# Four graph-network layers over radix-sorted edges with segment scans

A Trainium2 kernel in raw Bass, and a series of changes to it. Each change is traced through the code, then its result is given.

The kernel sorts the edges by source and by destination with two radix passes each: DVE builds one-hot rows, PE counts and ranks them in PSUM, and Pool scatters the payload to DRAM by indirect DMA. Four layers follow, in which Pool gathers node rows, DVE applies layer norms and segment scans, and Pool scatters the results. Most loops run `TURNS` = 14 turns over two buffers `b`, with `C` = 14 edge columns per chunk. Scan results cross partitions through `carries`, which uses PE transposes into `carry_ps`. Semaphores order the engines, and for each buffer a scatter semaphore that counts 16 per DMA tells DVE and ACT when `row_c[b]` and `put[b]` may be rewritten.

## The inputs

The reference program's inputs, by name, type and shape:

~~~text
x: float32 [100000, 32]
src: int32 [50000]
dst: int32 [50000]
edge_attr_16: float32 [50000, 16]
edge_weight: float32 [50000]
L1_gnn_w: float32 [4, 32, 32]
L1_gnn_fc_w: float32 [1, 64]
L1_gnn_fc_b: float32 [1]
L1_gnn_bias: float32 [32]
L2_gnn_W1: float32 [80, 56]
L2_gnn_b1: float32 [56]
L2_gnn_W2: float32 [56, 32]
L2_gnn_b2: float32 [32]
~~~

## The kernel

This version passes the check below. Parts that the changes do not touch are left out, as marked.

~~~python
from contextlib import ExitStack
import numpy as np
import concourse.bass as bass
from concourse import mybir
ALU = mybir.AluOpType
ACT = mybir.ActivationFunctionType
AX = mybir.AxisListType
F32 = mybir.dt.float32
F16 = mybir.dt.float16
I32 = mybir.dt.int32
P = 128
N = 100000
E = 50000
F = 32
H = 4
A = 16
MID = 56
C = 14
T = 392
CHUNKS = T // C
TURNS = CHUNKS // 2
EP = P * T
ROWS = 784
NP = P * ROWS
NC = ROWS // CHUNKS
LOW = 256
HIGH = 391
PADKEY = (HIGH - 1) * LOW + LOW - 1
RW = 36
WS, WD = 3, 2 + A
CAT = 2 * F + A + 1
BIG = 1.5e38
SKIP = 200000.0
assert T % (2 * C) == 0 and EP >= E and NP >= N and PADKEY >= N and (2 * C) % 4 == 0
def build_gnn(nc, x, src, dst, attr, ew, w, fc_w, fc_b, bias, W1, b1, W2, b2, out):
    mid_table = [nc.dram_tensor(f"mid_table{k}", (EP, W), F32).ap() for k, W in enumerate((WS, WD))]
    edge_table = [nc.dram_tensor(f"edge_table{k}", (EP, W), F32).ap() for k, W in enumerate((WS, WD))]
    x1_table = nc.dram_tensor("x1_table", (NP, F), F32).ap()
    x2_table = nc.dram_tensor("x2_table", (NP, RW), F32).ap()
    x3_table = nc.dram_tensor("x3_table", (NP, F), F32).ap()
    h1_table = nc.dram_tensor("h1_table", (P, T * F), F32).ap()
    with ExitStack() as ctx:
        def sb(name, shape, dt=F32):
            return ctx.enter_context(nc.sbuf_tensor(name, shape, dt))
        def sem(name):
            return ctx.enter_context(nc.semaphore(name))
        def sems(name, n=2):
            return [sem(f"{name}{i}") for i in range(n)]
        digits_row = sb("digits_row", [P, T], F16)
# ... lines 50 to 61 left out
        X = sb("X", [P, T, F])
        SEG = sb("SEG", [P, T + 1, F])
        PAY = [SEG[:, :, :].rearrange("p t f -> p (t f)")[:, 0:T * W].rearrange("p (t w) -> p t w", w=W)
# ... lines 65 to 100 left out
        sqr = sb("sqr", [P, NC, F])
        ha = sb("ha", [P, C, F])
        hb = sb("hb", [P, C, F])
        a_dst_flat = a_dst[:, :, :].rearrange("p h t -> p (h t)")
        a_src_flat = a_src[:, :, :].rearrange("p h t -> p (h t)")
        cat = a_dst_flat[:, 0:C * CAT].rearrange("p (c k) -> p c k", k=CAT)
        catT = a_src_flat[:, 0:4 * P]
        hid = a_src_flat[0:MID, 4 * P:8 * P]
        hidT = a_src_flat[0:MID + 1, 8 * P:12 * P]
        node_in_all = sb("node_in", [P, 2, NC * RW])
        node_in = [node_in_all[:, b, :].rearrange("p (r w) -> p r w", w=RW) for b in range(2)]
        prod = node_in_all[:, :, :].rearrange("p b n -> p (b n)")[:, 0:C * H * F]\
            .rearrange("p (c h f) -> p c h f", h=H, f=F)
        node_out = [sb(f"node_out{b}", [P, NC, F]) for b in range(2)]
        w_all = X[:, 0:P, :]
        w_prod = X[:, P:2 * P, :]
        fcw_sb = sb("fcw_sb", [P, 2 * F])
        edge_prev = sb("edge_prev", [P, 1])
        edge_next = sb("edge_next", [P, 1])
        ends = sb("ends", [P, 2, F])
        endsT = sb("endsT", [F, 2, P])
        carryT = sb("carryT", [F, P + 1])
        carry = sb("carry", [P, F])
        hist_ps = ctx.enter_context(nc.psum_tensor("hist_ps", [P, 512], F32))
        count_ps = [ctx.enter_context(nc.psum_tensor(f"count_ps{b}", [P, 512], F32)) for b in range(2)]
        turn_ps = [ctx.enter_context(nc.psum_tensor(f"turn_ps{b}", [P, 512], F32)) for b in range(2)]
        y_ps = ctx.enter_context(nc.psum_tensor("y_ps", [P, 512], F32))
        hid_ps = ctx.enter_context(nc.psum_tensor("hid_ps", [P, 512], F32))
        carry_ps = ctx.enter_context(nc.psum_tensor("carry_ps", [P, 512], F32))
        turns = {e: sem(f"turns_{e}") for e in ("dve", "act", "pool", "sp", "pe")}
        dve_chain = sem("dve_chain")
        consts_iota, consts_load, consts_dve = sem("consts_iota"), sem("consts_load"), sem("consts_dve")
        edges_in = sem("edges_in")
        attr_copied = sem("attr_copied")
        hist_hot, hist_free, hist_done, base_ready = sem("hist_hot"), sem("hist_free"), sem("hist_done"), sem("base_ready")
        rank_hot, rank_free, rank_ready, rank_read, rank_done = (
            sem("rank_hot"), sem("rank_free"), sem("rank_ready"), sem("rank_read"), sem("rank_done"))
        rows_ready, pay_ready = sems("rows_ready"), sems("pay_ready")
        sort_scatter = [sems(f"sort_scatter{n}_") for n in range(4)]
        pass_written, pass_loaded, pay_free, pay_made = sem("pass_written"), sem("pass_loaded"), sem("pay_free"), sem("pay_made")
        ends_ready, ends_turned, carry_ready, carry_turned = (
# ... lines 142 to 144 left out
        gathers = {n: sems(f"gather_{n}_") for n in ("l0", "l1", "l2", "l3")}
        scatters = {n: sems(f"scatter_{n}_") for n in ("l0", "l1", "l2", "l3")}
        put_ready = sems("put_ready")
        layer_done = sem("layer_done")
        layer_start = sem("layer_start")
        init_in, init_out, init_padded = sems("init_in"), sems("init_out"), sems("init_padded")
        tables_ready = sem("tables_ready")
        h1_ready, h1_stored, h1_loaded, h1_used = sems("h1_ready"), sems("h1_stored"), sems("h1_loaded"), sems("h1_used")
        h1_all = sem("h1_all")
        e_ready, p_ready = sem("e_ready"), sem("p_ready")
        q_ready, q_free, y_ready, y_used = sem("q_ready"), sem("q_free"), sem("y_ready"), sem("y_used")
        turned, copied = sem("turned"), sem("copied")
        attr_loaded, attr_used = sems("attr_loaded"), sems("attr_used")
        cat_ready, cat_used, hid_ready, hid_copied, hid_act, v_ready = (
            sem("cat_ready"), sem("cat_used"), sem("hid_ready"), sem("hid_copied"), sem("hid_act"), sem("v_ready"))
        node_loaded, node_used, node_ready, node_stored = (
            sems("node_loaded"), sems("node_used"), sems("node_ready"), sems("node_stored"))
        nodes_done = sem("nodes_done")
        staging_set = sem("staging_set")
        def take(eng, s, n=1):
            eng.wait_ge(s, n)
            eng.sem_inc(s, -n)
        def landed(eng, name, s, value):
            eng.wait_ge(s, value)
            eng.sem_inc(turns[name], 1)
        block = ctx.enter_context(nc.Block())
        GROUPS = [(0, 4), (4, 8), (8, 12), (12, 14)]
        @block.gpsimd
        def _(pool):
            nc.gpsimd.iota(digits_row[:, :], [[1, T]], base=0, channel_multiplier=0,
                           allow_small_or_imprecise_dtypes=True)
            nc.gpsimd.memset(ident[:, :], 0.0)
            nc.gpsimd.memset(before[:, :], 1.0)
            nc.gpsimd.memset(rest[:, :], 1.0)
            nc.gpsimd.memset(ones16[:, :], 1.0)
            nc.gpsimd.memset(first_row[:, :], 1.0)
            pool.drain().then_inc(consts_iota, 1)
            pool.wait_ge(consts_iota, 1)
            nc.gpsimd.affine_select(out=ident[:, :], in_=ident[:, :], compare_op=ALU.not_equal, fill=1.0,
                                    base=0, pattern=[[-1, P]], channel_multiplier=1).then_inc(consts_iota, 1)
            nc.gpsimd.affine_select(out=before[:, :], in_=before[:, :], compare_op=ALU.is_ge, fill=0.0,
                                    base=-1, pattern=[[1, P]], channel_multiplier=-1).then_inc(consts_iota, 1)
            nc.gpsimd.affine_select(out=rest[:, :], in_=rest[:, :], compare_op=ALU.is_ge, fill=0.0,
                                    base=0, pattern=[[-1, P]], channel_multiplier=1).then_inc(consts_iota, 1)
            nc.gpsimd.affine_select(out=first_row[:, :], in_=first_row[:, :], compare_op=ALU.is_ge, fill=0.0,
                                    base=0, pattern=[[0, P]], channel_multiplier=-1).then_inc(consts_iota, 1)
            pool.wait_ge(staging_set, 1)
            def gather(b, way, table, width, s):
                for j in range(C):
                    pool.indirect_dma_start(
                        got[b][:, way, j * width:(j + 1) * width], None, table,
                        bass.IndirectOffsetOnAxis(ap=row_c[b][:, way, j:j + 1], axis=0),
                        bounds_check=N - 1, oob_is_err=False).then_inc(s, 16)
            def scatter(b, table, data, width, s, bound):
                for j in range(C):
                    pool.indirect_dma_start(
                        table, bass.IndirectOffsetOnAxis(ap=row_c[b][:, 1, j:j + 1], axis=0),
                        data[:, j * width:(j + 1) * width], None,
                        bounds_check=bound, oob_is_err=False).then_inc(s, 16)
            for k, W in enumerate((WS, WD)):
                for n in range(2):
                    with pool.Fori(0, TURNS) as i:
                        for b in range(2):
                            take(pool, rows_ready[b])
                            take(pool, pay_ready[b])
                            scatter(b, (mid_table, edge_table)[n][k],
                                    put[b][:, :], W,
                                    sort_scatter[2 * k + n][b], EP - 1)
                    for b in range(2):
                        pool.wait_ge(sort_scatter[2 * k + n][b], 16 * C * TURNS)
                    pool.sem_inc(pass_written, 1)
            for layer, (table, width, ways, target, wide) in enumerate((
                    (x, F, 2, x1_table, F), (x1_table, F, 1, x2_table, RW),
                    (x2_table, RW, 2, x3_table, F), (x3_table, F, 1, out, F))):
                name = f"l{layer}"
                with pool.Fori(0, TURNS) as i:
                    for b in range(2):
                        take(pool, rows_ready[b])
                        for way in range(ways):
                            gather(b, way, table, width, gathers[name][b])
                if layer == 0:
                    pool.wait_ge(tables_ready, 1)
                if layer == 2:
                    pool.wait_ge(nodes_done, 1)
                with pool.Fori(0, TURNS) as i:
                    for b in range(2):
                        take(pool, put_ready[b])
                        scatter(b, target, put[b][:, :], wide, scatters[name][b], N - 1)
                for b in range(2):
                    pool.wait_ge(scatters[name][b], 16 * C * TURNS)
                pool.sem_inc(layer_done, 1)
        @block.sync
        def _(sp):
            sp.dma_start(key_i[:, :], src.rearrange("(p t) -> p t", t=T)).then_inc(edges_in, 16)
            sp.dma_start(ew_sb[:, :], ew.rearrange("(p t) -> p t", t=T)).then_inc(edges_in, 16)
            sp.dma_start(src_row[0][:, :], dst.rearrange("(p t) -> p t", t=T)).then_inc(edges_in, 16)
            sp.dma_start(w_all.rearrange("p t f -> p (t f)"),
                         w.rearrange("h f o -> (h f o)").rearrange("(a n) -> a n", a=1)
                         .to_broadcast([P, H * F * F])).then_inc(consts_load, 16)
            sp.dma_start(fcw_sb[:, :], fc_w.to_broadcast([P, 2 * F])).then_inc(consts_load, 16)
            sp.dma_start(fcb_sb[:, :], fc_b.rearrange("(a n) -> a n", a=1).to_broadcast([P, 1])).then_inc(consts_load, 16)
            sp.dma_start(bias_sb[:, :], bias.rearrange("(a n) -> a n", a=1).to_broadcast([P, F])).then_inc(consts_load, 16)
            sp.dma_start(w_stack[:, :], w.rearrange("h f o -> (h f) o")).then_inc(consts_load, 16)
            sp.dma_start(W1_sb[0:CAT - 1, :], W1).then_inc(consts_load, 16)
            sp.dma_start(W1_sb[CAT - 1:CAT, :], b1.rearrange("(a n) -> a n", a=1)).then_inc(consts_load, 16)
            sp.dma_start(W2_sb[0:MID, :], W2).then_inc(consts_load, 16)
            sp.dma_start(W2_sb[MID:MID + 1, :], b2.rearrange("(a n) -> a n", a=1)).then_inc(consts_load, 16)
# ... lines 252 to 265 left out
            sp.sem_inc(tables_ready, 1)
            for k, W in enumerate((WS, WD)):
                if k == 1:
                    sp.wait_ge(pay_free, 1)
# ... lines 270 to 272 left out
                for n in range(2):
# ... lines 274 to 277 left out
                    if n == 1:
                        tv = rows.rearrange("(p t) w -> p t w", t=T)
                        sp.dma_start(edge_prev[1:P, :], tv[0:P - 1, T - 1, k:k + 1],
                                     allow_slow_non_contiguous=True).then_inc(pass_loaded, 16)
                        sp.dma_start(edge_next[0:P - 1, :], tv[1:P, 0, k:k + 1],
                                     allow_slow_non_contiguous=True).then_inc(pass_loaded, 16)
            h1v = h1_table.rearrange("p (c n) -> p c n", c=CHUNKS)
            with sp.Fori(0, TURNS) as i:
# ... lines 286 to 305 left out
        def _(act):
            act.wait_ge(staging_set, 1)
            for b in range(2):
                act.sem_inc(node_used[b], 1)
            with act.Fori(0, TURNS) as i:
                for b in range(2):
                    take(act, init_in[b], 16)
                    nc.scalar.activation(node_in[b][:, :, 0:F], node_out[b][:, :, :], ACT.Copy).then_inc(init_padded[b], 1)
                    take(act, init_out[b], 32)
                    act.sem_inc(node_used[b], 1)
            for k, W in enumerate((WS, WD)):
                if k == 1:
                    act.wait_ge(edges_in, 16 * 6)
                    nc.scalar.activation(PAY[1][:, :, 2:WD], scan_in.rearrange("p (t a) -> p t a", a=A),
                                         ACT.Copy).then_inc(attr_copied, 1)
                for n in range(2):
                    take(act, pay_made)
                    with act.Fori(0, TURNS) as i:
                        for b in range(2):
                            landed(act, "act", sort_scatter[2 * k + n][b], i * (16 * C))
                            pc = put[b][:, 0:C * W].rearrange("p (c w) -> p c w", w=W)
                            nc.scalar.activation(pc, PAY[k][:, bass.ts(i * 2 + b, C), :], ACT.Copy).then_inc(pay_ready[b], 1)
            def root(n, m=1):
                for _ in range(m):
                    take(act, var_ready)
                    nc.scalar.activation(std[:, 0:n], var[:, 0:n], ACT.Sqrt).then_inc(std_ready, 1)
            with act.Fori(0, TURNS) as i:
                root(C, 4)
            with act.Fori(0, TURNS) as i:
                root(C, 2)
            with act.Fori(0, TURNS) as i:
                root(C, 2)
            take(act, e_ready)
            nc.scalar.activation(a_dst[:, :, :], a_dst[:, :, :], ACT.Exp).then_inc(p_ready, 1)
            with act.Fori(0, TURNS) as i:
                for b in range(2):
                    for g, (j0, j1) in enumerate(GROUPS):
                        take(act, turned)
                        nc.scalar.activation(catT[:, 0:(j1 - j0) * P], turn_ps[g % 2][:, 0:(j1 - j0) * P],
                                             ACT.Copy).then_inc(copied, 1)
            x3v = x3_table.rearrange("(p r) f -> p r f", p=P)
            ov = out.rearrange("(p r) f -> p r f", p=P)
            with act.Fori(0, TURNS) as i:
                for b in range(2):
                    root(C)
                    root(C)
                    root(C)
                    for g, (j0, j1) in enumerate(GROUPS):
                        n = (j1 - j0) * P
                        take(act, turned)
                        nc.scalar.activation(catT[0:CAT, 0:n], turn_ps[g % 2][0:CAT, 0:n], ACT.Copy).then_inc(copied, 1)
                        take(act, hid_ready)
                        nc.scalar.activation(hid[:, 0:n], hid_ps[0:MID, 0:n], ACT.Copy).then_inc(hid_copied, 1)
                    root(NC)
                    c = i * 2 + b
                    take(act, node_ready[b])
                    act.dma_start(x3v[:, bass.ts(c, NC), :], node_out[b][:, :, :]).then_inc(node_stored[b], 16)
                    act.dma_start(ov[:, bass.ts(c, NC), :], node_out[b][:, :, :]).then_inc(node_stored[b], 16)
            for b in range(2):
                take(act, node_stored[b], 32)
            act.sem_inc(nodes_done, 1)
            with act.Fori(0, TURNS) as i:
                root(C, 2)
            with act.Fori(0, TURNS) as i:
                root(C, 2)
            with act.Fori(0, TURNS) as i:
                root(C, 2)
        @block.tensor
        def _(pe):
            pe.wait_ge(consts_iota, 5)
            pe.wait_ge(consts_dve, 1)
            pe.wait_ge(consts_load, 16 * 9)
            def turn_ends():
                take(pe, ends_ready)
                nc.tensor.transpose(carry_ps[0:F, 0:P], ends[:, 0, :], ident[:, :])
                nc.tensor.transpose(carry_ps[0:F, P:2 * P], ends[:, 1, :], ident[:, :]).then_inc(ends_turned, 1)
                take(pe, carry_ready)
                nc.tensor.transpose(carry_ps[:, 256:256 + F], carryT[:, 0:P], ident[0:F, 0:F]).then_inc(carry_turned, 1)
            for k in range(2):
                for n, R in enumerate((LOW, HIGH)):
                    take(pe, hist_hot)
                    nc.tensor.matmul(hist_ps[:, 0:R], ones16[:, :], onehot[3][:, 0:R], start=True, stop=True)\
                        .then_inc(hist_free, 4)
                    with pe.Fori(0, TURNS) as i:
                        for j in range(2 * C):
                            pe.wait_ge(hist_hot, j + 1)
                            nc.tensor.matmul(hist_ps[:, 0:R], ones16[:, :], onehot[j % 4][:, 0:R],
                                             start=False, stop=True, skip_group_check=True).then_inc(hist_free, 1)
                        pe.sem_inc(hist_hot, -2 * C)
                    take(pe, base_ready)
                    for q in range(2):
                        nc.tensor.matmul(count_ps[q][:, 0:R], first_row[:, :], base[:, 0:R], start=True, stop=True,
                                         skip_group_check=True)
                    with pe.Fori(0, TURNS) as i:
                        for j in range(2 * C):
                            pe.wait_ge(rank_hot, j + 1)
                            nc.tensor.matmul(count_ps[j % 2][:, 0:R], before[:, :], onehot[j % 4][:, 0:R],
                                             start=False, stop=True, skip_group_check=True).then_inc(rank_ready, 1)
                            pe.wait_ge(rank_read, j + 1)
                            nc.tensor.matmul(count_ps[1 - j % 2][:, 0:R], rest[:, :], onehot[(j - 1) % 4][:, 0:R],
                                             start=False, stop=True, skip_group_check=True).then_inc(rank_free, 1)
                            nc.tensor.matmul(count_ps[1 - j % 2][:, 0:R], ones16[:, :], onehot[j % 4][:, 0:R],
                                             start=False, stop=True, skip_group_check=True).then_inc(rank_done, 1)
                        pe.sem_inc(rank_hot, -2 * C)
                        pe.sem_inc(rank_read, -2 * C)
# ... lines 411 to 414 left out
            with pe.Fori(0, TURNS) as i:
                for b in range(2):
                    take(pe, q_ready)
                    for g, (j0, j1) in enumerate(GROUPS):
                        for j in range(j0, j1):
                            t = nc.tensor.transpose(turn_ps[g % 2][:, (j - j0) * P:(j - j0 + 1) * P],
# ... lines 421 to 425 left out
                        for j in range(j0, j1):
                            t = nc.tensor.matmul(y_ps[:, j * F:(j + 1) * F], catT[:, (j - j0) * P:(j - j0 + 1) * P],
                                                 w_stack[:, :], start=True, stop=True, skip_group_check=True)
                        t.then_inc(q_free, 1)
                        if g == 3:
# ... lines 431 to 436 left out
            with pe.Fori(0, TURNS) as i:
                for b in range(2):
                    take(pe, cat_ready)
                    for g, (j0, j1) in enumerate(GROUPS):
                        n = (j1 - j0) * P
                        for j in range(j0, j1):
# ... lines 443 to 445 left out
                        take(pe, copied)
                        nc.tensor.matmul(hid_ps[0:MID, 0:n], W1_sb[:, :], catT[0:CAT, 0:n], start=True, stop=True,
                                         skip_group_check=True).then_inc(hid_ready, 1)
                        take(pe, hid_act)
                        if g == 0:
                            take(pe, y_used)
                        for j in range(j0, j1):
                            t = nc.tensor.matmul(y_ps[:, j * F:(j + 1) * F], hidT[:, (j - j0) * P:(j - j0 + 1) * P],
                                                 W2_sb[:, :], start=True, stop=True, skip_group_check=True)
                        t.then_inc(v_ready, 1)
                    pe.wait_ge(v_ready, 4)
# ... lines 457 to 461 left out
        def _(dve):
            v = nc.vector
            chain = [0]
            def link(ins):
                chain[0] += 1
                ins.then_inc(dve_chain, 1)
                dve.wait_ge(dve_chain, chain[0])
            def chain_end():
                if chain[0]:
                    dve.sem_inc(dve_chain, -chain[0])
                chain[0] = 0
            def per_row(a, n, f=F):
                return a.unsqueeze(2).to_broadcast([P, n, f])
            def per_feature(a, n, f=F):
                return a.unsqueeze(1).to_broadcast([P, n, f])
            def layernorm_relu(src_ap, dst_ap, n):
                link(v.tensor_reduce(sums[:, 0:n], src_ap, AX.X, ALU.add))
                link(v.tensor_scalar(sums[:, 0:n], sums[:, 0:n], 1.0 / F, None, ALU.mult))
                link(v.tensor_tensor(cen[:, 0:n, :], src_ap, per_row(sums[:, 0:n], n), ALU.subtract))
                link(v.tensor_tensor(sqr[:, 0:n, :], cen[:, 0:n, :], cen[:, 0:n, :], ALU.mult))
                link(v.tensor_reduce(var[:, 0:n], sqr[:, 0:n, :], AX.X, ALU.add))
                link(v.tensor_scalar(var[:, 0:n], var[:, 0:n], 1.0 / F, 1e-5, ALU.mult, ALU.add))
                root(n)
                link(v.tensor_tensor(cen[:, 0:n, :], cen[:, 0:n, :], per_row(std[:, 0:n], n), ALU.mult))
                link(v.tensor_scalar(dst_ap, cen[:, 0:n, :], 0.0, None, ALU.max))
            def root(n):
                dve.sem_inc(var_ready, 1)
                take(dve, std_ready)
                link(v.reciprocal(std[:, 0:n], std[:, 0:n]))
# ... lines 491 to 507 left out
            chain_end()
            def carries(op, values, factors, f, back=False):
                neutral = 0.0 if op == ALU.add else -BIG
                link(v.tensor_copy(ends[:, 0, 0:f], values))
                link(v.tensor_copy(ends[:, 1, 0:f], factors.to_broadcast([P, f])))
                dve.sem_inc(ends_ready, 1)
                take(dve, ends_turned)
                link(v.tensor_copy(endsT[:, :, :], carry_ps[0:F, 0:2 * P].rearrange("f (a p) -> f a p", a=2)))
                if op == ALU.max:
                    link(v.tensor_scalar(endsT[:, 1, :], endsT[:, 1, :], -1.0, BIG, ALU.add, ALU.mult))
                op0 = ALU.mult if op == ALU.add else ALU.add
                link(v.memset(carryT[:, :], neutral))
# ... lines 520 to 527 left out
            for k, W in enumerate((WS, WD)):
# ... lines 529 to 538 left out
                for n, R in enumerate((LOW, HIGH)):
# ... lines 540 to 551 left out
                    with dve.Fori(0, TURNS) as i:
                        for b in range(2):
                            link(v.tensor_scalar(digit_c[:, :], digit[:, bass.ts(i * 2 + b, C)], 1.0, None, ALU.mult))
                            for j in range(C):
                                g = b * C + j
                                dve.wait_ge(hist_free, g + 1)
                                v.tensor_scalar(onehot[g % 4][:, 0:R], digits_row[:, 0:R], digit_c[:, j:j + 1], None,
                                                ALU.is_equal).then_inc(hist_hot, 1)
                            v.drain()
                        dve.sem_inc(hist_free, -2 * C)
                        chain_end()
                    take(dve, hist_free, 4)
                    link(v.tensor_copy(hist_sb[:, 0:R], hist_ps[:, 0:R]))
                    link(v.tensor_tensor_scan(base[:, 0:R], onesT[:, 0:R], hist_sb[:, 0:R], 0.0, ALU.mult, ALU.add))
# ... lines 566 to 570 left out
                    chain_end()
                    with dve.Fori(0, TURNS) as i:
                        for b in range(2):
                            link(v.tensor_scalar(digit_c[:, :], digit[:, bass.ts(i * 2 + b, C)], 1.0, None, ALU.mult))
                            def make_hot(j):
                                g = b * C + j
                                dve.wait_ge(rank_free, g + 1)
                                v.tensor_scalar(onehot[g % 4][:, 0:R], digits_row[:, 0:R], digit_c[:, j:j + 1], None,
                                                ALU.is_equal).then_inc(rank_hot, 1)
                            make_hot(0)
                            for j in range(C):
                                g = b * C + j
                                if j + 1 < C:
                                    make_hot(j + 1)
                                dve.wait_ge(rank_ready, g + 1)
                                v.tensor_tensor_reduce((junk, hist_sb)[g % 2][:, 0:R], count_ps[g % 2][:, 0:R], onehot[g % 4][:, 0:R],
                                                       1.0, 0.0, ALU.mult, ALU.add, rank_c[:, j:j + 1]).then_inc(rank_read, 1)
                            landed(dve, "dve", sort_scatter[2 * k + n][b], i * (16 * C))
                            v.drain()
                            if n == 0:
                                link(v.tensor_copy(int_c[:, 0, :], rank_c[:, :]))
                                link(v.tensor_scalar(int_c[:, 1, :], int_c[:, 0, :], 7, None, ALU.logical_shift_right))
                                link(v.tensor_scalar(int_c[:, 0, :], int_c[:, 0, :], P - 1, None, ALU.bitwise_and))
                                link(v.tensor_copy(flt_c[:, :, :], int_c[:, :, :]))
                                link(v.scalar_tensor_tensor(out=rank_c[:, :], in0=flt_c[:, 0, :], scalar=float(T),
                                                            in1=flt_c[:, 1, :], op0=ALU.mult, op1=ALU.add))
                            v.tensor_copy(row_c[b][:, 1, :], rank_c[:, :]).then_inc(rows_ready[b], 1)
                        dve.sem_inc(rank_free, -2 * C)
                        dve.sem_inc(rank_ready, -2 * C)
                        chain_end()
                    take(dve, rank_free, 3)
                    take(dve, rank_done, T)
                    take(dve, rank_read)
                dve.wait_ge(pass_loaded, 16 * (4 + 4 * k))
                S, D = PAY[k][:, :, 0], PAY[k][:, :, 1]
# ... lines 606 to 628 left out
            def scan_chunk(c, data, factors, neutral_op, op):
                for f in range(F):
                    ins = v.tensor_tensor_scan(SEG[:, bass.ds(c * C + 1, C), f], factors, data[:, :, f],
                                               SEG[:, bass.ds(c * C, 1), f], neutral_op, op)
                link(ins)
            def give_rows(b, c, sides):
                for way, rows in sides:
                    link(v.tensor_copy(row_c[b][:, way, :], rows[:, bass.ts(c, C)]))
                dve.sem_inc(rows_ready[b], 1)
            def passed(name, b, i, ways):
                landed(dve, "dve", gathers[name][b], (i + 1) * (16 * C * ways))
            def rows_of(b, way, width=F):
                return got[b][:, way, 0:C * width].rearrange("p (c w) -> p c w", w=width)
            def heads_dot(side, h_ap, dst_ap):
                link(v.tensor_tensor(prod[:, :, :, :],
                                     h_ap.unsqueeze(2).to_broadcast([P, C, H, F]),
                                     u_heads[:, side, :, :].unsqueeze(1).to_broadcast([P, C, H, F]), ALU.mult))
                link(v.tensor_reduce(dst_ap, prod[:, :, :, :].rearrange("p c h f -> p h c f"), AX.X, ALU.add))
# ... lines 647 to 649 left out
                    for way, rows in sides:
                        link(v.tensor_copy(row_c[b][:, way, :], rows[:, b * C:(b + 1) * C]))
                    dve.sem_inc(rows_ready[b], 1)
                chain_end()
                with dve.Fori(0, TURNS - 1) as i:
                    for b in range(2):
                        passed(name, b, i, ways)
                        body(b, i)
                        give_rows(b, i * 2 + b + 2, sides)
                    chain_end()
                for b in range(2):
                    passed(name, b, TURNS - 1, ways)
                    body(b, TURNS - 1)
                chain_end()
            def scatter_loop(name, k, body):
                with dve.Fori(0, TURNS) as i:
                    for b in range(2):
                        landed(dve, "dve", scatters[name][b], i * (16 * C))
                        link(v.tensor_copy(row_c[b][:, 1, :], out_row[k][:, bass.ts(i * 2 + b, C)]))
                        body(b, i * 2 + b)
                        dve.sem_inc(put_ready[b], 1)
                    chain_end()
            def neutral_column(value):
                link(v.memset(SEG[:, 0, :], value))
            def with_carry(c, k, dst_ap):
                link(v.tensor_tensor(dst_ap, per_row(whole[k][:, bass.ts(c, C)], C), per_feature(carry[:, :], C), ALU.mult))
                link(v.tensor_tensor(dst_ap, dst_ap, SEG[:, bass.ds(c * C + 1, C), :], ALU.add))
            def l0_gathered(b, i):
                c = i * 2 + b
                layernorm_relu(rows_of(b, 0), ha[:, :, :], C)
                layernorm_relu(rows_of(b, 1), hb[:, :, :], C)
                link(v.tensor_tensor(X[:, bass.ts(c, C), :], rows_of(b, 1), per_row(onesT[:, 0:C], C), ALU.mult))
                link(v.tensor_tensor(ha[:, :, :], ha[:, :, :], hb[:, :, :], ALU.subtract))
                link(v.tensor_tensor(ha[:, :, :], ha[:, :, :], per_row(ew_sb[:, bass.ts(c, C)], C), ALU.mult))
                scan_chunk(c, ha, same[0][:, bass.ts(c, C)], ALU.mult, ALU.add)
# ... lines 685 to 688 left out
            def l0_put(b, c):
                rows = put[b][:, 0:C * F].rearrange("p (c w) -> p c w", w=F)
                with_carry(c, 0, ha[:, :, :])
                link(v.tensor_tensor(rows, ha[:, :, :], X[:, bass.ts(c, C), :], ALU.add))
                link(v.tensor_tensor(X[:, bass.ts(c, C), :], rows, per_row(onesT[:, 0:C], C), ALU.mult))
                layernorm_relu(rows, hb[:, :, :], C)
                heads_dot(0, hb[:, :, :], a_src[:, :, bass.ts(c, C)])
            dve.wait_ge(tables_ready, 1)
            scatter_loop("l0", 0, l0_put)
            def per_head(a):
                return a.unsqueeze(1).to_broadcast([P, H, T])
            def spread_back(a, tmp, dst_ap):
                link(v.tensor_tensor(tmp[:, :, :], a[:, :, :], per_head(last[0][:, :]), ALU.mult))
                for h in range(H):
                    ins = v.tensor_tensor_scan(dst_ap[:, h, ::-1], more[:, ::-1], tmp[:, h, ::-1], 0.0, ALU.mult, ALU.add)
                link(ins)
                carries(ALU.add, dst_ap[:, :, 0], tail[:, 0:1], H, back=True)
                link(v.tensor_tensor(tmp[:, :, :], per_head(tail[:, :]),
                                     carry[:, 0:H].unsqueeze(2).to_broadcast([P, H, T]), ALU.mult))
                link(v.tensor_tensor(dst_ap[:, :, :], dst_ap[:, :, :], tmp[:, :, :], ALU.add))
# ... lines 709 to 711 left out
            def l1_gathered(b, i):
                c = i * 2 + b
                rows = put[b][:, 0:C * F].rearrange("p (c w) -> p c w", w=F)
                take(dve, h1_stored[b], 16)
                layernorm_relu(rows_of(b, 0), rows, C)
                dve.sem_inc(h1_ready[b], 1)
                heads_dot(1, rows, a_dst[:, :, bass.ts(c, C)])
# ... lines 719 to 727 left out
            link(v.scalar_tensor_tensor(out=a_dst[:, :, :], in0=scan_a[:, :, :], scalar=0.2, in1=scan_a[:, :, :],
                                        op0=ALU.mult, op1=ALU.max))
            link(v.tensor_scalar(junk[:, :], same[0][:, :], -1.0, BIG, ALU.add, ALU.mult))
            for h in range(H):
                ins = v.tensor_tensor_scan(scan_a[:, h, :], junk[:, :], a_dst[:, h, :], -BIG, ALU.add, ALU.max)
            link(ins)
            carries(ALU.max, scan_a[:, :, T - 1], whole[0][:, T - 1:T], H)
            link(v.tensor_scalar(junk[:, :], whole[0][:, :], -1.0, BIG, ALU.add, ALU.mult))
            for h in range(H):
                ins = v.scalar_tensor_tensor(out=scan_a[:, h, :], in0=junk[:, :], scalar=carry[:, h:h + 1],
# ... lines 738 to 775 left out
            def l1_put(b, c):
                rows = put[b][:, :].rearrange("p (c w) -> p c w", w=RW)
                with_carry(c, 0, ha[:, :, :])
                link(v.tensor_tensor(rows[:, :, 0:F], ha[:, :, :], X[:, bass.ts(c, C), :], ALU.add))
                link(v.tensor_scalar(rows[:, :, F], deg[0][:, bass.ts(c, C)], 1.0, None, ALU.mult))
            scatter_loop("l1", 0, l1_put)
            neutral_column(-BIG)
            dve.wait_ge(layer_done, 2)
            link(v.memset(hidT, 1.0))
            link(v.memset(cat, 1.0))
            for b in range(2):
                dve.sem_inc(attr_used[b], 1)
                dve.sem_inc(node_stored[b], 32)
                dve.sem_inc(node_used[b], 1)
            link(v.tensor_scalar(digit[:, :], same[1][:, :], -1.0, BIG, ALU.add, ALU.mult))
            link(v.tensor_scalar(base[:, :], whole[1][:, :], -1.0, BIG, ALU.add, ALU.mult))
            chain_end()
            def l2_gathered(b, i):
# ... lines 794 to 806 left out
                dve.sem_inc(cat_ready, 1)
                for g, (j0, j1) in enumerate(GROUPS):
                    n = (j1 - j0) * P
                    take(dve, hid_copied)
# ... lines 811 to 829 left out
            def l2_put(b, c):
                rows = put[b][:, 0:C * F].rearrange("p (c w) -> p c w", w=F)
                x2 = X[:, bass.ts(c, C), :]
                link(v.tensor_tensor(ha[:, :, :], x2, per_row(onesT[:, 0:C], C), ALU.mult))
                layernorm_relu(ha[:, :, :], hb[:, :, :], C)
                link(v.tensor_tensor(rows, per_row(base[:, bass.ts(c, C)], C), per_feature(carry[:, :], C), ALU.add))
                link(v.tensor_tensor(rows, rows, SEG[:, bass.ds(c * C + 1, C), :], ALU.max))
                link(v.tensor_tensor(rows, rows, hb[:, :, :], ALU.max))
                link(v.tensor_tensor(rows, rows, ha[:, :, :], ALU.add))
                link(v.tensor_tensor(x2, rows, per_row(onesT[:, 0:C], C), ALU.mult))
# ... lines 840 to 844 left out
            def l3_gathered(b, i):
                c = i * 2 + b
                layernorm_relu(rows_of(b, 0), ha[:, :, :], C)
                link(v.tensor_tensor(ha[:, :, :], ha[:, :, :], per_row(more[:, bass.ts(c, C)], C), ALU.mult))
                scan_chunk(c, ha, same[1][:, bass.ts(c, C)], ALU.mult, ALU.add)
# ... lines 850 to 852 left out
            def l3_put(b, c):
                rows = put[b][:, 0:C * F].rearrange("p (c w) -> p c w", w=F)
                with_carry(c, 1, ha[:, :, :])
                link(v.tensor_scalar(var[:, 0:C], deg[1][:, bass.ts(c, C)], 1.0, None, ALU.mult))
                root(C)
                link(v.tensor_tensor(ha[:, :, :], ha[:, :, :], per_row(std[:, 0:C], C), ALU.mult))
                link(v.tensor_tensor(rows, ha[:, :, :], X[:, bass.ts(c, C), :], ALU.add))
            scatter_loop("l3", 1, l3_put)
            dve.wait_ge(layer_done, 4)
_INS = ["x", "src", "dst", "edge_attr_16", "edge_weight", "L1_gnn_w", "L1_gnn_fc_w", "L1_gnn_fc_b", "L1_gnn_bias",
        "L2_gnn_W1", "L2_gnn_b1", "L2_gnn_W2", "L2_gnn_b2"]
def kernel(**inputs):
    import concourse.bacc as _bacc
    from concourse.bass_utils import run_bass_kernel_spmd as _run
    def padded(a, rows, fill):
        a = np.asarray(a)
        return np.concatenate([a, np.full((rows - a.shape[0],) + a.shape[1:], fill, a.dtype)])
# ... lines 870 to 874 left out
    given["edge_weight"] = padded(given["edge_weight"], EP, 0)
    nc = _bacc.Bacc("TRN2", target_bir_lowering=False, num_devices=1)
    arrays, args = {}, []
    for n in _INS:
        a = given[n]
        arrays[f"in_{n}_dram"] = a
        args.append(nc.dram_tensor(f"in_{n}_dram", a.shape, mybir.dt.from_np(a.dtype), kind="ExternalInput").ap())
    out = nc.dram_tensor("out_0_dram", (NP, F), F32, kind="ExternalOutput").ap()
# ... lines 883 to 886 left out
~~~

## The check

Each version is built for the chip and then run in the instruction-level simulator with its race detector on. The run must end, and the outputs must be finite and agree with the reference within bounds. A version can fail by a data race (a PSUM bank conflict among them), a semaphore race, a deadlock, NaN or inf, wrong values, a read of memory that it has not written, or a refusal by the build. The simulator fills memory that was never written with NaN and refuses most reads of bytes that still belong to an earlier tile.

## Change 1, to the kernel above

~~~diff
--- before.py
+++ after.py
@@ -115,6 +115,7 @@
         w_all = X[:, 0:P, :]
         w_prod = X[:, P:2 * P, :]
         fcw_sb = sb("fcw_sb", [P, 2 * F])
+        primer = sb("primer", [16, F])
         edge_prev = sb("edge_prev", [P, 1])
         edge_next = sb("edge_next", [P, 1])
         ends = sb("ends", [P, 2, F])
@@ -161,6 +162,9 @@
             sems("node_loaded"), sems("node_used"), sems("node_ready"), sems("node_stored"))
         nodes_done = sem("nodes_done")
         staging_set = sem("staging_set")
+        PRIMED = [s for pair in (*sort_scatter, *scatters.values()) for s in pair]
+        PRIME = 16
+        primer_row = bias.rearrange("(a n) -> a n", a=1)
         def take(eng, s, n=1):
             eng.wait_ge(s, n)
             eng.sem_inc(s, -n)
@@ -189,6 +193,8 @@
             nc.gpsimd.affine_select(out=first_row[:, :], in_=first_row[:, :], compare_op=ALU.is_ge, fill=0.0,
                                     base=0, pattern=[[0, P]], channel_multiplier=-1).then_inc(consts_iota, 1)
             pool.wait_ge(staging_set, 1)
+            for n, s in enumerate(PRIMED):
+                pool.dma_start(primer[n:n + 1, :], primer_row).then_inc(s, 16)
             def gather(b, way, table, width, s):
                 for j in range(C):
                     pool.indirect_dma_start(
@@ -211,7 +217,7 @@
                                     put[b][:, :], W,
                                     sort_scatter[2 * k + n][b], EP - 1)
                     for b in range(2):
-                        pool.wait_ge(sort_scatter[2 * k + n][b], 16 * C * TURNS)
+                        pool.wait_ge(sort_scatter[2 * k + n][b], PRIME + 16 * C * TURNS)
                     pool.sem_inc(pass_written, 1)
             for layer, (table, width, ways, target, wide) in enumerate((
                     (x, F, 2, x1_table, F), (x1_table, F, 1, x2_table, RW),
@@ -231,7 +237,7 @@
                         take(pool, put_ready[b])
                         scatter(b, target, put[b][:, :], wide, scatters[name][b], N - 1)
                 for b in range(2):
-                    pool.wait_ge(scatters[name][b], 16 * C * TURNS)
+                    pool.wait_ge(scatters[name][b], PRIME + 16 * C * TURNS)
                 pool.sem_inc(layer_done, 1)
         @block.sync
         def _(sp):
@@ -322,7 +328,7 @@
                     take(act, pay_made)
                     with act.Fori(0, TURNS) as i:
                         for b in range(2):
-                            landed(act, "act", sort_scatter[2 * k + n][b], i * (16 * C))
+                            landed(act, "act", sort_scatter[2 * k + n][b], i * (16 * C) + PRIME)
                             pc = put[b][:, 0:C * W].rearrange("p (c w) -> p c w", w=W)
                             nc.scalar.activation(pc, PAY[k][:, bass.ts(i * 2 + b, C), :], ACT.Copy).then_inc(pay_ready[b], 1)
             def root(n, m=1):
@@ -585,7 +591,7 @@
                                 dve.wait_ge(rank_ready, g + 1)
                                 v.tensor_tensor_reduce((junk, hist_sb)[g % 2][:, 0:R], count_ps[g % 2][:, 0:R], onehot[g % 4][:, 0:R],
                                                        1.0, 0.0, ALU.mult, ALU.add, rank_c[:, j:j + 1]).then_inc(rank_read, 1)
-                            landed(dve, "dve", sort_scatter[2 * k + n][b], i * (16 * C))
+                            landed(dve, "dve", sort_scatter[2 * k + n][b], i * (16 * C) + PRIME)
                             v.drain()
                             if n == 0:
                                 link(v.tensor_copy(int_c[:, 0, :], rank_c[:, :]))
@@ -664,7 +670,7 @@
             def scatter_loop(name, k, body):
                 with dve.Fori(0, TURNS) as i:
                     for b in range(2):
-                        landed(dve, "dve", scatters[name][b], i * (16 * C))
+                        landed(dve, "dve", scatters[name][b], i * (16 * C) + PRIME)
                         link(v.tensor_copy(row_c[b][:, 1, :], out_row[k][:, bass.ts(i * 2 + b, C)]))
                         body(b, i * 2 + b)
                         dve.sem_inc(put_ready[b], 1)
~~~

The change has Pool issue one small DMA from `bias` into a new `primer` buffer for each `sort_scatter` and `scatters` semaphore, and raises the waits on those semaphores by `PRIME`. Two things are to be checked: whether every wait on `sort_scatter` and `scatters` counts the extra 16 exactly, and whether each priming DMA is issued before any engine needs its increment to go on.

`PRIMED` lists 4 pairs of `sort_scatter` and 4 of `scatters`, 16 semaphores, and each gets one `then_inc(s, 16)`. Scatters add 16 * 14 = 224 per turn, 3136 over 14 turns. ACT's `landed`, DVE's rank-loop `landed` and the one in `scatter_loop` ask for `i * (16 * C) + PRIME`; Pool's two end waits ask for 3152. Pool scatters turn i only after `rows_ready[b]` and `pay_ready[b]`, or `put_ready[b]`, which are raised behind that turn's `landed`. So until that wait passes, no more than one primer and 14 * i scatters can have been issued on the semaphore, and the threshold is their exact sum.

Pool issues all 16 primers straight after `pool.wait_ge(staging_set, 1)`, ahead of its first `take(pool, rows_ready[b])`. In the kernel above, DVE's turn-1 `landed` already needed 224 from scatters behind that same Pool wait, and the rank loop's body, printed whole, does not raise `staging_set`; the flag comes from outside that loop. Each primer fills its own row of the 16-row `primer`, so the transfers do not overlap. Every increment arrives without needing a wait that it feeds.

Verdict: it passes the check.

Result: the version passed the check.

## Change 2, to the kernel above

~~~diff
--- before.py
+++ after.py
@@ -390,7 +390,7 @@
                         for j in range(2 * C):
                             pe.wait_ge(hist_hot, j + 1)
                             nc.tensor.matmul(hist_ps[:, 0:R], ones16[:, :], onehot[j % 4][:, 0:R],
-                                             start=False, stop=True, skip_group_check=True).then_inc(hist_free, 1)
+                                             start=False, stop=(j == 2 * C - 1), skip_group_check=True).then_inc(hist_free, 1)
                         pe.sem_inc(hist_hot, -2 * C)
                     take(pe, base_ready)
                     for q in range(2):
~~~

The change sets `stop` on the looped histogram matmuls into `hist_ps` only for the last of each turn's `2 * C`, instead of on every one. Two things are to be checked: whether `hist_ps` is read only after a matmul with `stop` set has completed, and whether each `start=False` matmul, including a turn's first, still adds to the counts already in `hist_ps`.

The first histogram matmul carries `start=True, stop=True` and raises `hist_free` by 4; the 14 * 28 = 392 looped ones raise it by 1 each. DVE lowers it by 28 per turn, 392 in all, then runs `take(dve, hist_free, 4)`, which needs all 396 increments. These sit on the matmuls themselves, and the Trainium skill's TensorE page says matmuls complete in program order. The last is j = 27 of turn 13, for which `j == 2 * C - 1` is true. Only after it does `v.tensor_copy(hist_sb[:, 0:R], hist_ps[:, 0:R])` read, so the first place holds.

`hist_ps` is 512 fp32 per partition, one 2 KiB bank. The `start=True` matmul writes columns `0:R` on all 128 partitions and sets their written-bits; the looped matmuls address the same elements with `start=False`. The skill's PSUM page states that the last-matmul flag behaves like no flag and that bits stay set until the next first-matmul there. A turn's j = 0 therefore adds, as j = 1 to 27 do. `skip_group_check=True` remains on every looped matmul. The counts are unchanged.

Verdict: it passes the check.

Result: the version passed the check.

## Change 3, on top of change 2

~~~diff
--- before.py
+++ after.py
@@ -29,7 +29,7 @@
 RW = 36
 WS, WD = 3, 2 + A
 CAT = 2 * F + A + 1
-BIG = 1.5e38
+BIG = 3.0e38
 SKIP = 200000.0
 assert T % (2 * C) == 0 and EP >= E and NP >= N and PADKEY >= N and (2 * C) % 4 == 0
 def build_gnn(nc, x, src, dst, attr, ew, w, fc_w, fc_b, bias, W1, b1, W2, b2, out):
~~~

The change doubles the masking constant `BIG` from 1.5e38 to 3.0e38. Two things are to be checked: whether every sum of two `-BIG` terms, as in the `scan_a` scans and `l2_put`, stays in fp32 range or is replaced by a finite operand of the following max, and whether `carries` with `ALU.max` puts only finite values in `carryT` before its transpose into `carry_ps`.

The scan `v.tensor_tensor_scan(scan_a[:, h, :], junk[:, :], a_dst[:, h, :], -BIG, ALU.add, ALU.max)` adds and takes the max in one instruction, so only the max with a finite `a_dst` is written. `l2_put` splits the two: one line writes `base` plus `carry` into `rows`, a view of `put[b]`, and the next takes the max with `SEG`. `base` is (whole - 1) * `BIG`, which is -3.0e38 where `whole` is 0. `with_carry` shows that `whole` marks the rows that take the carry; partition 0 has no earlier partition, so its 14 rows should have `whole` 0, though the lines that fill it are left out, and its carry is the neutral -3.0e38. In the first chunk, b = 0, the sum is -6.0e38, beyond fp32's 3.4e38, and 14 * 32 elements of `put[0]` become -inf. This place breaks.

In `carries`, `v.memset(carryT[:, :], neutral)` writes -3.0e38, and the factor in `endsT` is 0 or -3.0e38. Both are in range, so these lines bring no infinity to the transpose.

The following max with a finite `SEG` would discard the -inf; the rule broken is the check's, by which a version can fail by NaN or inf.

Verdict: it produces NaN or inf.

Result: the version produced NaN or inf.

~~~text
NonfiniteError: put0 has 448 nonfinite elements, 0.78125%
~~~
